# Row sums moved from the Vector engine to accumulating GpSimd DMAs, block pooling split between a folded buffer and the image, bands resized

A Trainium2 kernel in raw Bass, reviewed for correctness before it was run.

## The reference

~~~python
import numpy as np
import jax
import jax.numpy as jnp
def _softmax(x, axis=-1):
    return jax.nn.softmax(x, axis=axis)
def _gelu(x):
    return jax.nn.gelu(x, approximate=True)
def _silu(x):
    return jax.nn.silu(x)
def _sigmoid(x):
    return jax.nn.sigmoid(x)
def _layernorm(x, axis=-1, eps=1e-5):
    m = jnp.mean(x, axis=axis, keepdims=True)
    v = jnp.var(x, axis=axis, keepdims=True)
    return (x - m) / jnp.sqrt(v + eps)
def _scatter_add(tgt, idx, src, axis=0):
    return tgt.at[idx].add(src)
def _segment_sum(src, seg, n):
    return jax.ops.segment_sum(src, seg, n)
kernel_name = 'mk_conv_seq_d1_conv_nchw128_1a1f66'
def setup_inputs(seed: int = 0):
    np.random.seed(seed)
    _w = jnp.asarray
    def _rec_inputs():
        import jax
        import jax.numpy as jnp
        _gk = jax.random.key(seed)
        x = -0.0003957 + 1 * jax.random.normal(jax.random.fold_in(_gk, 1), (32, 128, 56, 56), jnp.float32)
        return x
    x = _rec_inputs()
    def _L0_conv_setup():
        import jax, jax.numpy as jnp
        import numpy as np
        POOL_K = 8
        THRESH = 0.05
        EPS = 1e-05
        def _round_ste(x):
            return x + jax.lax.stop_gradient(jnp.round(x) - x)
        def _quant_act_uint(x, scale, bits):
            n = 2.0 ** bits - 1.0
            return jnp.clip(_round_ste(x / scale), 0.0, n) * scale
        def _quant_weight_per_oc(w, bits):
            n = 2.0 ** (bits - 1) - 1.0
            s = jnp.max(jnp.abs(w), axis=(1, 2, 3), keepdims=True) / n
            return jnp.clip(_round_ste(w / s), -n, n) * s
        def _conv(x, w):
            return jax.lax.conv_general_dilated(x, w, window_strides=(1, 1), padding=((1, 1), (1, 1)), dimension_numbers=('NCHW', 'OIHW', 'NCHW'))
        def _predictor_mask(x):
            B, C, H, W = x.shape
            pooled = x.reshape(B, C, H // POOL_K, POOL_K, W // POOL_K, POOL_K).mean(axis=(3, 5))
            m = pooled >= THRESH
            m = jnp.repeat(jnp.repeat(m, POOL_K, axis=2), POOL_K, axis=3)
            return jax.lax.stop_gradient(m)
        key = jax.random.key(seed)
        k1, k2, k3 = jax.random.split(key, 3)
        x = jax.random.normal(k1, (32, 128, 56, 56), jnp.float32)
        w_high = jax.random.normal(k2, (128, 128, 3, 3), jnp.float32) * 0.05
        w_low = jax.random.normal(k3, (128, 128, 3, 3), jnp.float32) * 0.05
        return {'x': x, 'w_high': w_high, 'w_low': w_low, 'act_scale_high': jnp.float32(0.02), 'act_scale_low': jnp.float32(0.04)}
    _L0_conv_all = _L0_conv_setup()
    _L0_conv_in = {k: v for k, v in _L0_conv_all.items() if k in ('w_high', 'w_low', 'act_scale_high', 'act_scale_low', )}
    del _L0_conv_all
    return {
        "x": x,
        "L0_conv_w_high": _L0_conv_in["w_high"],
        "L0_conv_w_low": _L0_conv_in["w_low"],
        "L0_conv_act_scale_high": _L0_conv_in["act_scale_high"],
        "L0_conv_act_scale_low": _L0_conv_in["act_scale_low"],
    }
def reference(x, L0_conv_w_high, L0_conv_w_low, L0_conv_act_scale_high, L0_conv_act_scale_low):
    import jax
    import jax.numpy as jnp
    def _L0_conv_ref(x, w_high, w_low, act_scale_high, act_scale_low):
        import jax, jax.numpy as jnp
        import numpy as np
        POOL_K = 8
        THRESH = 0.05
        EPS = 1e-05
        def _round_ste(x):
            return x + jax.lax.stop_gradient(jnp.round(x) - x)
        def _quant_act_uint(x, scale, bits):
            n = 2.0 ** bits - 1.0
            return jnp.clip(_round_ste(x / scale), 0.0, n) * scale
        def _quant_weight_per_oc(w, bits):
            n = 2.0 ** (bits - 1) - 1.0
            s = jnp.max(jnp.abs(w), axis=(1, 2, 3), keepdims=True) / n
            return jnp.clip(_round_ste(w / s), -n, n) * s
        def _conv(x, w):
            return jax.lax.conv_general_dilated(x, w, window_strides=(1, 1), padding=((1, 1), (1, 1)), dimension_numbers=('NCHW', 'OIHW', 'NCHW'))
        def _predictor_mask(x):
            B, C, H, W = x.shape
            pooled = x.reshape(B, C, H // POOL_K, POOL_K, W // POOL_K, POOL_K).mean(axis=(3, 5))
            m = pooled >= THRESH
            m = jnp.repeat(jnp.repeat(m, POOL_K, axis=2), POOL_K, axis=3)
            return jax.lax.stop_gradient(m)
        mask = _predictor_mask(x)
        x_high = jnp.where(mask, x, EPS)
        x_low = jnp.where(mask, EPS, x)
        y_high = _conv(_quant_act_uint(x_high, act_scale_high, 8), _quant_weight_per_oc(w_high, 8))
        y_low = _conv(_quant_act_uint(x_low, act_scale_low, 4), _quant_weight_per_oc(w_low, 4))
        return y_high + y_low
    def _gn(v, G=32, eps=1e-5):
        B_, C_, H_, W_ = v.shape
        g = v.reshape(B_, G, C_ // G, H_, W_)
        m = jnp.mean(g, axis=(2, 3, 4), keepdims=True)
        s = jnp.var(g, axis=(2, 3, 4), keepdims=True)
        return ((g - m) / jnp.sqrt(s + eps)).reshape(v.shape)
    def _ln_c(v, eps=1e-6):
        m = jnp.mean(v, axis=1, keepdims=True)
        s = jnp.var(v, axis=1, keepdims=True)
        return (v - m) / jnp.sqrt(s + eps)
    def _ln_t(v, eps=1e-5):
        m = jnp.mean(v, axis=-1, keepdims=True)
        s = jnp.var(v, axis=-1, keepdims=True)
        return (v - m) / jnp.sqrt(s + eps)
    def _to_tokens(v):
        B_, C_, H_, W_ = v.shape
        return v.reshape(B_, C_, H_ * W_).transpose(0, 2, 1)
    def _from_tokens(t, like):
        B_, C_, H_, W_ = like.shape
        return t.transpose(0, 2, 1).reshape(B_, C_, H_, W_)
    x = _L0_conv_ref(x, L0_conv_w_high, L0_conv_w_low, L0_conv_act_scale_high, L0_conv_act_scale_low)
    return x
_drawn_inputs = setup_inputs
def setup_inputs(seed=0):
    import zlib
    import numpy as np
    out = dict(_drawn_inputs(seed))
    spreads = {}
    factors = {}
    for name, (base, spread) in spreads.items():
        noise = np.random.default_rng([zlib.crc32(name.encode()), seed]).standard_normal(out[name].shape)
        drawn = base * np.exp(spread * noise) if base else spread * noise
        out[name] = jnp.asarray(drawn.astype(out[name].dtype))
    for name, factor in factors.items():
        out[name] = (out[name] * factor).astype(out[name].dtype)
    return out
~~~

## The kernel before

This version passed the check below.

~~~python
from contextlib import ExitStack
import concourse.bass as bass
from concourse import mybir
ALU = mybir.AluOpType
ACT = mybir.ActivationFunctionType
AX = mybir.AxisListType
F32 = mybir.dt.float32
F16 = mybir.dt.float16
I16 = mybir.dt.int16
POOL = 8
THRESH = 0.05
EPS = 1e-5
TAPS = 9
BITS = {"h": (8, 8), "l": (4, 4)}
def conv_program(nc, x, w_high, w_low, scales, y):
    B, C, H, W = x.shape
    OC = w_high.shape[0]
    P = 128
    assert C == P and OC == P and H == 56 and W == 56 and B % 2 == 0 and B >= 6
    BY, BX = H // POOL, W // POOL
    HW = H * W
    PITCH = W + 2
    EVEN = (H // 2 + 1) * PITCH + 4
    PLANE = 2 * EVEN
    PAIRS = H // 2
    BAND = ((0, 8), (8, 6), (14, 6), (20, 8))
    BANDS = len(BAND)
    N_MAX = 8 * W
    assert N_MAX <= 512 and sum(count for _, count in BAND) == PAIRS
    SUMS = PAIRS * PITCH + 2
    CUT = (0, 3, BY)
    PART = [(CUT[q], CUT[q + 1]) for q in range(2)]
    FAST = (2, 3)
    FAST_AT = BAND[FAST[0]][0]
    FAST_PAIRS = PAIRS - FAST_AT
    FAST_SUMS = FAST_PAIRS * PITCH + 2
    G1, G0, G21, G01, G2, GP, GM = range(0, 21, 3)
    MATS = 21
    FIRST_MATS = 15
    BORDERS = 8
    TILES = 3
    xd = x.rearrange("b c h w -> b c (h w)")
    yd = y.rearrange("b c h w -> b c (h w)")
    with ExitStack() as ctx:
        def sb(name, shape, dt):
            return ctx.enter_context(nc.sbuf_tensor(name, shape, dt))
        def sem(name):
            return ctx.enter_context(nc.semaphore(name))
        psum = ctx.enter_context(nc.psum_tensor("psum", [P, 8, 512], F32))
        BANK = [{"A": 4 * s, "B": 4 * s + 1, "T": 4 * s + 2,
                 "M0": 4 * s, "M3": 4 * s + 1, "M1": 4 * s + 2, "M2": 4 * s + 3} for s in range(2)]
        xbuf = [sb(f"xbuf{p}", [P, HW], F32) for p in range(2)]
        ybuf = [sb(f"ybuf{p}", [P, HW], F32) for p in range(2)]
        rounded = {k: [sb(f"rounded_{k}{p}", [P, HW], I16) for p in range(2)] for k in "hl"}
        clipped = {k: sb(f"clipped_{k}", [P, HW], F16) for k in "hl"}
        planes = [sb(f"planes{p}", [P, 2, PLANE], F16) for p in range(2)]
        plane = {k: [planes[p][:, j, :] for p in range(2)] for j, k in enumerate("lh")}
        rowsums = [sb(f"rowsums{p}", [P, 2, SUMS], F16) for p in range(2)]
        rowsum = {k: [rowsums[p][:, j, :] for p in range(2)] for j, k in enumerate("lh")}
        outer = [sb(f"outer{p}", [P, 2, 2, FAST_SUMS], F16) for p in range(2)]
        inner = [sb(f"inner{p}", [P, 2, FAST_SUMS], F16) for p in range(2)]
        halves = [sb(f"halves{p}", [P, BY, POOL // 2 * W], F32) for p in range(2)]
        pooled = sb("pooled", [P, BY * BX], F32)
        chosen = sb("chosen", [P, BY * BX], F16)
        mask = {k: [sb(f"mask_{k}{p}", [P, BY, W], F16) for p in range(2)] for k in "hl"}
        shared = [sb(f"shared{s}", [P, N_MAX], F32) for s in range(2)]
        middle = {b: sb(f"middle{b}", [P, 2, BAND[b][1] * W], F32) for b in FAST}
        neg_out_scale = sb("neg_out_scale", [P, 1], F32)
        wraw = {k: sb(f"wraw_{k}", [P, TAPS, C], F32) for k in "hl"}
        wint = sb("wint", [P, TAPS, C], I16)
        wq = {k: sb(f"wq_{k}", [P, TAPS, C], F16) for k in "hl"}
        wT = {k: sb(f"wT_{k}", [P, MATS, OC], F16) for k in "hl"}
        ident = {v: sb(f"ident{j}", [P, P], F16) for j, v in enumerate((1.0, -1.0, 0.5, -0.5))}
        zero = sb("zero", [P, 1], F16)
        warm = sb("warm", [P, 1], F16)
        act_scales_sb = sb("act_scales", [P, 2], F32)
        act_scale = {k: act_scales_sb[:, j:j + 1] for j, k in enumerate("lh")}
        inv_act = {k: sb(f"inv_act_{k}", [P, 1], F32) for k in "hl"}
        eps_int = {k: sb(f"eps_int_{k}", [P, 1], I16) for k in "hl"}
        q_eps = {k: sb(f"q_eps_{k}", [P, 1], F32) for k in "hl"}
        neg_q_eps = {k: sb(f"neg_q_eps_{k}", [P, 1], F32) for k in "hl"}
        w_max = {k: sb(f"w_max_{k}", [P, 1], F32) for k in "hl"}
        w_scale = {k: sb(f"w_scale_{k}", [P, 1], F32) for k in "hl"}
        w_inv = {k: sb(f"w_inv_{k}", [P, 1], F32) for k in "hl"}
        ones = sb("ones", [P, 1], F16)
        one = sb("one", [P, 1], F32)
        out_scale = {k: sb(f"out_scale_{k}", [P, 1], F32) for k in "hl"}
        inv_high = sb("inv_high", [P, 1], F32)
        ratio = sb("ratio", [P, 1], F32)
        eps_sum = {k: sb(f"eps_sum_{k}", [P, 1], F32) for k in "hl"}
        bias_part = {k: sb(f"bias_part_{k}", [P, 1], F32) for k in "hl"}
        bias = sb("bias", [P, 1], F32)
        s_scales = sem("scales_loaded")
        s_w = {k: sem(f"w_loaded_{k}") for k in "hl"}
        s_ident = sem("ident_ready")
        s_chain = {e: sem(f"setup_chain_{e}") for e in ("vector", "gpsimd")}
        s_w_inv = {k: sem(f"w_inv_ready_{k}") for k in "hl"}
        s_act = sem("act_scales_ready")
        s_border = [sem(f"borders_ready{p}") for p in range(2)]
        s_w_sum = {k: sem(f"w_sum_ready_{k}") for k in "hl"}
        s_eps_sum = {k: sem(f"eps_sum_ready_{k}") for k in "hl"}
        s_out_scales = sem("out_scales_ready")
        s_ratio = sem("ratio_ready")
        s_bias = sem("bias_ready")
        s_wq = {k: sem(f"wq_ready_{k}") for k in "hl"}
        s_wt = {k: sem(f"w_transposed_{k}") for k in "hl"}
        s_wT = {k: sem(f"wT_ready_{k}") for k in "hl"}
        s_x_start = sem("x_start_loaded")
        s_x = [sem(f"x_loaded{p}") for p in range(2)]
        s_pooled = sem("x_pooled")
        s_chosen = sem("blocks_chosen")
        s_mask = {k: sem(f"mask_ready_{k}") for k in "hl"}
        s_round = {k: sem(f"rounded_ready_{k}") for k in "hl"}
        s_clip = {k: sem(f"clipped_ready_{k}") for k in "hl"}
        s_plane = {k: sem(f"plane_ready_{k}") for k in "hl"}
        s_outer = sem("outer_differences_ready")
        s_inner = sem("inner_differences_ready")
        s_middle = sem("middle_sums_ready")
        s_neg = sem("neg_out_scale_ready")
        s_rowsum = {k: sem(f"rowsum_ready_{k}") for k in "hl"}
        s_half = sem("upper_halves_landed")
        s_halves = sem("halves_landed")
        s_low = sem("low_product")
        s_low_inner = sem("low_inner_products")
        s_scaled = sem("low_scaled")
        s_scaled_inner = sem("low_inner_scaled")
        s_high = sem("high_product")
        s_shared = sem("shared_ready")
        s_out = sem("y_rows_ready")
        s_stored = [sem(f"y_stored{p}") for p in range(2)]
        block = ctx.enter_context(nc.Block())
        def rows(flat, at, stride, count):
            return bass.AP(flat.tensor, flat.offset + at, [list(flat.ap[0]), [stride, count], [1, W]])
        PRODUCTS = {"T": ((None, G1),), "A": ((0, G0), (2, G21)), "B": ((1, G01), (3, G2)),
                    "M1": ((None, GP),), "M2": (("d1-d2", GM),), "M0": (("d0-d2", G0),), "M3": (("d3-d1", G2),)}
        def moving(k, p, band, row, dx):
            t0, count = BAND[band]
            j = "lh".index(k)
            if row == "d1-d2":
                return rows(inner[p][:, j, :], (t0 - FAST_AT) * PITCH + 1 + dx, PITCH, count)
            if row in ("d0-d2", "d3-d1"):
                return rows(outer[p][:, j, int(row == "d0-d2"), :], (t0 - FAST_AT) * PITCH + 1 + dx, PITCH, count)
            if row is None:
                return rows(rowsum[k][p], t0 * PITCH + 1 + dx, PITCH, count)
            return rows(plane[k][p], (1 - row % 2) * EVEN + (t0 + row // 2) * PITCH + 1 + dx, PITCH, count)
        def columns(band):
            return BAND[band][1] * W
        def fast_index(n, band):
            return len(FAST) * (n - 1) + FAST.index(band)
        def prepared(n, q=1):
            return n + 1 + q
        def first_image(n):
            return isinstance(n, int) and n == 0
        def fast(n, band):
            return band in FAST and not first_image(n)
        def early(n):
            return isinstance(n, int) and n < 2
        def over_images(eng, body):
            body(0, 0, 2)
            body(0, 1, 2)
            with eng.Fori(1, B // 2 - 1) as i:
                body(i, 0, 2)
                body(i, 1, 2)
            body(B // 2 - 1, 0, 1)
            body(B // 2 - 1, 1, 0)
        SUMMED = {}
        for dx in range(3):
            SUMMED[G1 + dx] = ((3 + dx, 1.0),)
            SUMMED[G0 + dx] = ((dx, 1.0),)
            SUMMED[G2 + dx] = ((6 + dx, 1.0),)
            SUMMED[G21 + dx] = ((6 + dx, 1.0), (3 + dx, -1.0))
            SUMMED[G01 + dx] = ((dx, 1.0), (3 + dx, -1.0))
            SUMMED[GP + dx] = ((dx, 0.5), (3 + dx, 0.5), (6 + dx, 0.5))
            SUMMED[GM + dx] = ((dx, 0.5), (3 + dx, -0.5), (6 + dx, 0.5))
        PER_BANK = 4
        TURNS = ((0, 2 * PER_BANK), (2 * PER_BANK, FIRST_MATS), (FIRST_MATS, MATS))
        MIDDLE_BANKS = {"l": (0, 1), "h": (3, 7)}
        w_sum = {"l": psum[:, 3, 0:1], "h": psum[:, 7, 0:1]}
        def turned(k, t):
            if t < FIRST_MATS:
                return psum[:, 4 + t // PER_BANK, t % PER_BANK * OC:(t % PER_BANK + 1) * OC]
            at = (t - FIRST_MATS) % 3 * OC
            return psum[:, MIDDLE_BANKS[k][(t - FIRST_MATS) // 3], at:at + OC]
        def setup_link(eng, name):
            count = [0]
            def link(ins):
                count[0] += 1
                ins.then_inc(s_chain[name], 1)
                eng.wait_ge(s_chain[name], count[0])
            return link
        @block.sync
        def _(sp):
            cut = PART[0][1] * POOL * W
            sp.dma_start(act_scales_sb[:, :], scales).then_inc(s_scales, 16)
            sp.dma_start(wraw["l"][:, :, :], w_low).then_inc(s_w["l"], 16)
            sp.dma_start(xbuf[0][:, 0:cut], xd[0, :, 0:cut]).then_inc(s_x_start, 16)
            sp.dma_start(wraw["h"][:, :, :], w_high).then_inc(s_w["h"], 16)
            sp.dma_start(xbuf[0][:, cut:HW], xd[0, :, cut:HW]).then_inc(s_x[0], 16)
            sp.dma_start(xbuf[1][:, :], xd[1, :, :]).then_inc(s_x[1], 16)
            def value(n, v):
                return v if isinstance(n, int) else sp.snap(v)
            def load_after(i, p):
                n = 2 * i + p
                sp.wait_ge(s_pooled, value(n, prepared(n)))
                sp.wait_ge(s_round["l"], value(n, 2 * n + 2))
                sp.wait_ge(s_round["h"], value(n, 2 * n + 2))
                sp.dma_start(xbuf[p][:, :], xd[bass.ds(2 * i + p + 2, 1), :, :].rearrange("b c n -> (b c) n")
                             ).then_inc(s_x[p], 16)
            half = 2 * BAND[2][0] * W
            PARTS = ((0, half), (half, HW))
            def store(i, p, part):
                n = 2 * i + p
                a, b = PARTS[part]
                sp.wait_ge(s_out, 8 * n + 4 * part + 4)
                sp.dma_start(yd[bass.ds(n, 1), :, a:b].rearrange("b c n -> (b c) n"), ybuf[p][:, a:b]
                             ).then_inc(s_stored[p], 16)
            load_after(0, 0)
            load_after(0, 1)
            def step(i, p, load=True):
                store(i, p, 0)
                if load:
                    load_after(i + 1, p)
                store(i, p, 1)
            step(0, 0)
            step(0, 1)
            with sp.Fori(1, B // 2 - 2) as i:
                step(i, 0)
                step(i, 1)
            for i in range(B // 2 - 2, B // 2):
                step(i, 0, load=False)
                step(i, 1, load=False)
            sp.wait_ge(s_stored[0], 32 * (B // 2))
            sp.wait_ge(s_stored[1], 32 * (B // 2))
        @block.gpsimd
        def _(pool):
            nc.gpsimd.memset(zero[:, :], 0.0).then_inc(s_ident, 1)
            nc.gpsimd.memset(ones[:, :], 1.0).then_inc(s_ident, 1)
            nc.gpsimd.memset(one[:, :], 1.0).then_inc(s_ident, 1)
            for v in ident:
                nc.gpsimd.memset(ident[v][:, :], 0.0).then_inc(s_ident, 1)
            pool.wait_ge(s_ident, 7)
            for v in ident:
                nc.gpsimd.affine_select(out=ident[v][:, :], in_=ident[v][:, :], compare_op=ALU.not_equal, fill=v,
                                        base=0, pattern=[[-1, P]], channel_multiplier=1).then_inc(s_ident, 1)
            pool.wait_ge(s_act, 1)
            def borders(p):
                for k in "lh":
                    flat = plane[k][p]
                    last = H // 2 * PITCH
                    sides = bass.AP(flat.tensor, flat.offset + PITCH,
                                    [list(flat.ap[0]), [EVEN + PITCH, 2], [PITCH, H // 2 - 1], [1, 2]])
                    for part in (flat[:, 0:2], sides, flat[:, last:EVEN + PITCH + 2],
                                 flat[:, EVEN + last + PITCH:PLANE]):
                        shape = list(part.shape)
                        src = zero[:, :]
                        for _ in shape[2:]:
                            src = src.unsqueeze(2)
                        nc.gpsimd.tensor_scalar(part, src.to_broadcast(shape), neg_q_eps[k][:, 0:1], 1.0, ALU.add,
                                                ALU.mult).then_inc(s_border[p], 1)
            link = setup_link(pool, "gpsimd")
            borders(0)
            for k in "lh":
                pool.wait_ge(s_w_inv[k], 1)
                nc.gpsimd.tensor_tensor(out_scale[k][:, :], w_scale[k][:, :], act_scale[k], ALU.mult
                                        ).then_inc(s_out_scales, 1)
            borders(1)
            pool.wait_ge(s_out_scales, 2)
            for k in "lh":
                pool.wait_ge(s_eps_sum[k], 1)
                link(nc.gpsimd.tensor_tensor(bias_part[k][:, :], eps_sum[k][:, :], out_scale[k][:, :], ALU.mult))
            nc.gpsimd.tensor_tensor(bias[:, :], bias_part["h"][:, :], bias_part["l"][:, :], ALU.add
                                    ).then_inc(s_bias, 1)
            def block_halves(i, p):
                n = 2 * i + p
                image = xd[bass.ds(n, 1), :, :].rearrange("b c (a h r) -> (b c) a h r", h=2, r=POOL // 2 * W)
                pool.wait_ge(s_pooled, prepared(n - 2))
                nc.gpsimd.dma_start(halves[p][:, :, :], image[:, :, 0, :]).then_inc(s_half, 16)
                pool.wait_ge(s_half, 16 * (n - 1))
                nc.gpsimd.dma_start(halves[p][:, :, :], image[:, :, 1, :], accum_op=ALU.add).then_inc(s_halves, 16)
            block_halves(1, 0)
            block_halves(1, 1)
            block_halves(2, 0)
            with pool.Fori(1, B // 2 - 2) as i:
                block_halves(i + 1, 1)
                block_halves(i + 2, 0)
            block_halves(B // 2 - 1, 1)
        @block.tensor
        def _(pe):
            pe.wait_ge(s_ident, 11)
            def turn_weights(k, m):
                for t in range(*TURNS[m]):
                    parts = SUMMED[t]
                    for j, (tap, factor) in enumerate(parts):
                        last = nc.tensor.matmul(turned(k, t), wq[k][:, tap, :], ident[factor][:, :],
                                                start=(j == 0), stop=(j == len(parts) - 1))
                last.then_inc(s_wt[k], 1)
            def sum_weights(k):
                pe.wait_ge(s_wT[k], 2)
                taps = [g + dx for g in (G0, G1, G2) for dx in range(3)]
                for j, t in enumerate(taps):
                    last = nc.tensor.matmul(w_sum[k], wT[k][:, t, :], ones[:, :], start=(j == 0), stop=(j == TAPS - 1))
                last.then_inc(s_w_sum[k], 1)
            def products(k, p, band, tile):
                out = psum[:, BANK[band % 2][tile], 0:columns(band)]
                parts = [(row, mat + dx, dx) for row, mat in PRODUCTS[tile] for dx in range(3)]
                for j, (row, mat, dx) in enumerate(parts):
                    last = nc.tensor.matmul(out, wT[k][:, mat, :], moving(k, p, band, row, dx),
                                            start=(k == "l" and j == 0), stop=(j == len(parts) - 1),
                                            skip_group_check=True)
                return last
            def wait_prepared(signal, n, band):
                if first_image(n):
                    pe.wait_ge(signal, 1 if band == 0 else 2)
                elif band == 0:
                    pe.wait_ge(signal, prepared(n))
            def low(n, p, band):
                g = BANDS * n + band
                new = not (first_image(n) and band < 2)
                wait_prepared(s_rowsum["l"], n, band)
                if new:
                    pe.wait_ge(s_shared, g - 1)
                if fast(n, band):
                    if early(n):
                        pe.wait_ge(s_wT["l"], 4)
                        pe.wait_ge(s_wT["h"], 4)
                    products("l", p, band, "M1")
                    pe.wait_ge(s_inner, n)
                    products("l", p, band, "M2").then_inc(s_low_inner, 1)
                    pe.wait_ge(s_outer, n)
                    pe.wait_ge(s_out, 2 * g - 2)
                    products("l", p, band, "M0")
                    products("l", p, band, "M3").then_inc(s_low, 1)
                else:
                    products("l", p, band, "T")
                    if new:
                        pe.wait_ge(s_out, 2 * g - 2)
                    if first_image(n) and band == 0:
                        pe.wait_ge(s_wT["l"], 3)
                    products("l", p, band, "A")
                    if first_image(n) and band == 0:
                        pe.wait_ge(s_wT["l"], 4)
                    products("l", p, band, "B").then_inc(s_low, 1)
            def high(n, p, band):
                g = BANDS * n + band
                wait_prepared(s_rowsum["h"], n, band)
                if fast(n, band):
                    pe.wait_ge(s_scaled_inner, fast_index(n, band) + 1)
                    products("h", p, band, "M1").then_inc(s_high, 1)
                    products("h", p, band, "M2")
                    pe.wait_ge(s_scaled, g + 1)
                    products("h", p, band, "M0").then_inc(s_high, 1)
                    products("h", p, band, "M3").then_inc(s_high, 1)
                else:
                    pe.wait_ge(s_scaled, g + 1)
                    for tile in "TAB":
                        if first_image(n) and band == 0 and tile != "B":
                            pe.wait_ge(s_wT["h"], 1 if tile == "T" else 2)
                        products("h", p, band, tile).then_inc(s_high, 1)
            pe.wait_ge(s_wq["l"], 1)
            for m in range(3):
                turn_weights("l", m)
            def body(i, p, _):
                n = 2 * i + p
                if early(n):
                    pe.wait_ge(s_border[p], BORDERS)
                if first_image(n):
                    pe.wait_ge(s_wT["l"], 1)
                    low(n, p, 0)
                    pe.wait_ge(s_wq["h"], 1)
                    turn_weights("h", 0)
                    turn_weights("h", 1)
                    sum_weights("l")
                    high(n, p, 0)
                    sum_weights("h")
                    pe.wait_ge(s_eps_sum["h"], 1)
                    turn_weights("h", 2)
                    low(n, p, 1)
                    low(n, p, 2)
                    high(n, p, 1)
                    low(n, p, 3)
                    high(n, p, 2)
                    high(n, p, 3)
                    return
                for pair in range(BANDS // 2):
                    low(n, p, 2 * pair)
                    low(n, p, 2 * pair + 1)
                    high(n, p, 2 * pair)
                    high(n, p, 2 * pair + 1)
            over_images(pe, body)
        def elements(q):
            if q is None:
                return slice(0, HW)
            return slice(PART[q][0] * POOL * W, PART[q][1] * POOL * W)
        @block.scalar
        def _(act):
            def quantise(k, i, p, q):
                n = 2 * i + p
                if first_image(n):
                    part = elements(q)
                    if q == 0:
                        act.wait_ge(s_x_start, 16)
                    else:
                        act.wait_ge(s_x[p], 16)
                else:
                    part = slice(q * HW // 2, (q + 1) * HW // 2)
                    if q == 0:
                        act.wait_ge(s_x[p], 16 * i + 16)
                        if not early(n):
                            act.wait_ge(s_clip[k], prepared(n - 2))
                nc.scalar.activation(rounded[k][p][:, part], xbuf[p][:, part], ACT.Relu,
                                     scale=inv_act[k][:, 0:1]).then_inc(s_round[k], 1)
            def masks(n, p, q=None):
                a0, a1 = (0, BY) if q is None else PART[q]
                act.wait_ge(s_chosen, prepared(n, 1 if q is None else q))
                for k, sign, offset in (("l", -1.0, one[:, 0:1]), ("h", 1.0, 0.0)):
                    if not early(n):
                        act.wait_ge(s_plane[k], prepared(n - 2))
                    nc.scalar.activation(mask[k][p][:, a0:a1, :].rearrange("p a (b x) -> p (a b) x", x=POOL),
                                         chosen[:, a0 * BX:a1 * BX].unsqueeze(2).to_broadcast([P, (a1 - a0) * BX, POOL]),
                                         ACT.Identity, scale=sign, bias=offset).then_inc(s_mask[k], 1)
            def turned_weights(k, m):
                t0, t1 = TURNS[m]
                act.wait_ge(s_wt[k], m + 1)
                if m < 2:
                    made = psum[:, 4:8, :].rearrange("p b n -> p (b n)")[:, t0 * OC:t1 * OC]
                    nc.scalar.copy(wT[k][:, t0:t1, :].rearrange("p t o -> p (t o)"), made).then_inc(s_wT[k], 1)
                else:
                    for j, bank in enumerate(MIDDLE_BANKS[k]):
                        to = wT[k][:, t0 + 3 * j:t0 + 3 * j + 3, :].rearrange("p t o -> p (t o)")
                        nc.scalar.copy(to, psum[:, bank, 0:3 * OC]).then_inc(s_wT[k], 1)
            act.wait_ge(s_ident, 3)
            nc.scalar.activation(warm[:, :], zero[:, :], ACT.Relu)
            act.wait_ge(s_act, 1)
            quantise("l", 0, 0, 0)
            quantise("h", 0, 0, 0)
            turned_weights("l", 0)
            masks(0, 0, 0)
            turned_weights("l", 1)
            turned_weights("l", 2)
            quantise("l", 0, 0, 1)
            quantise("h", 0, 0, 1)
            def scale_banks(bank, count, band):
                banks = psum[:, bank:bank + count, 0:columns(band)]
                return nc.scalar.activation(banks, banks, ACT.Identity, scale=ratio[:, 0:1])
            def low_scaled(n, band):
                g = BANDS * n + band
                first = BANK[band % 2]["A"]
                if first_image(n) and band == 0:
                    act.wait_ge(s_ratio, 1)
                if fast(n, band):
                    inner_scaled(n, band)
                    outer_scaled(n, band)
                else:
                    act.wait_ge(s_low, g + 1)
                    scale_banks(first, 3, band).then_inc(s_scaled, 1)
            def inner_scaled(n, band):
                act.wait_ge(s_low_inner, fast_index(n, band) + 1)
                scale_banks(BANK[band % 2]["M1"], 2, band).then_inc(s_scaled_inner, 1)
            def outer_scaled(n, band):
                act.wait_ge(s_low, BANDS * n + band + 1)
                scale_banks(BANK[band % 2]["M0"], 2, band).then_inc(s_scaled, 1)
            def shared_tile(n, band):
                g = BANDS * n + band
                if first_image(n) and band == 0:
                    act.wait_ge(s_bias, 1)
                act.wait_ge(s_high, TILES * g + 1)
                nc.scalar.activation(shared[band % 2][:, 0:columns(band)], psum[:, BANK[band % 2]["T"], 0:columns(band)],
                                     ACT.Identity, bias=bias[:, 0:1], scale=out_scale["h"][:, 0:1]
                                     ).then_inc(s_shared, 1)
            def body(i, p, ahead):
                n = 2 * i + p
                def eps_weights(k):
                    act.wait_ge(s_w_sum[k], 1)
                    nc.scalar.activation(eps_sum[k][:, :], w_sum[k], ACT.Identity, scale=q_eps[k][:, 0:1]
                                         ).then_inc(s_eps_sum[k], 1)
                if first_image(n):
                    low_scaled(n, 0)
                    turned_weights("h", 0)
                    turned_weights("h", 1)
                    eps_weights("l")
                    masks(0, 0, 1)
                    eps_weights("h")
                    quantise("l", 0, 1, 0)
                    shared_tile(n, 0)
                    quantise("l", 0, 1, 1)
                    low_scaled(n, 1)
                    low_scaled(n, 2)
                    shared_tile(n, 1)
                    masks(1, 1)
                    for q in range(2):
                        quantise("h", 0, 1, q)
                    low_scaled(n, 3)
                    shared_tile(n, 2)
                    shared_tile(n, 3)
                    for q in range(2):
                        quantise("l", 1, 0, q)
                    turned_weights("h", 2)
                    return
                if early(n):
                    low_scaled(n, 0)
                    quantise("h", 1, 0, 0)
                    low_scaled(n, 1)
                    quantise("h", 1, 0, 1)
                    shared_tile(n, 0)
                    masks(2, 0)
                    shared_tile(n, 1)
                    quantise("l", 1, 1, 0)
                    low_scaled(n, 2)
                    quantise("l", 1, 1, 1)
                    inner_scaled(n, 3)
                    shared_tile(n, 2)
                    outer_scaled(n, 3)
                    shared_tile(n, 3)
                    for q in range(2):
                        quantise("h", 1, 1, q)
                    return
                if ahead > 0:
                    masks(n + 1, 1 - p)
                if ahead > 1:
                    quantise("l", i + 1, p, 0)
                low_scaled(n, 0)
                if ahead > 1:
                    quantise("l", i + 1, p, 1)
                low_scaled(n, 1)
                shared_tile(n, 0)
                if ahead > 1:
                    quantise("h", i + 1, p, 0)
                shared_tile(n, 1)
                if ahead > 1:
                    quantise("h", i + 1, p, 1)
                low_scaled(n, 2)
                inner_scaled(n, 3)
                shared_tile(n, 2)
                outer_scaled(n, 3)
                shared_tile(n, 3)
            over_images(act, body)
        @block.vector
        def _(dve):
            link = setup_link(dve, "vector")
            def act_scales():
                dve.wait_ge(s_scales, 16)
                for k in "lh":
                    top = 2.0 ** BITS[k][0] - 1.0
                    link(nc.vector.reciprocal(inv_act[k][:, :], act_scale[k]))
                    link(nc.vector.tensor_scalar(eps_int[k][:, :], inv_act[k][:, :], EPS, 0.0, ALU.mult, ALU.max))
                    link(nc.vector.tensor_scalar(q_eps[k][:, :], eps_int[k][:, :], top, None, ALU.min))
                    last = nc.vector.tensor_scalar(neg_q_eps[k][:, :], q_eps[k][:, :], -1.0, None, ALU.mult)
                    if k == "l":
                        link(last)
                    else:
                        last.then_inc(s_act, 1)
            def weights(k):
                dve.wait_ge(s_w[k], 16)
                link(nc.vector.tensor_reduce(w_max[k][:, :], wraw[k][:, :, :].rearrange("p t c -> p (t c)"), AX.X,
                                             ALU.max, apply_absolute_value=True))
                link(nc.vector.tensor_scalar(w_scale[k][:, :], w_max[k][:, :], 1.0 / (2.0 ** (BITS[k][1] - 1) - 1.0),
                                             None, ALU.mult))
                nc.vector.reciprocal(w_inv[k][:, :], w_scale[k][:, :]).then_inc(s_w_inv[k], 1)
                dve.wait_ge(s_w_inv[k], 1)
                top = 2.0 ** (BITS[k][1] - 1) - 1.0
                link(nc.vector.tensor_scalar(wint[:, :, :], wraw[k][:, :, :], w_inv[k][:, 0:1], None, ALU.mult))
                nc.vector.tensor_scalar(wq[k][:, 0:TAPS, :], wint[:, :, :], top, -top,
                                        ALU.min, ALU.max).then_inc(s_wq[k], 1)
            def low_ratio():
                dve.wait_ge(s_out_scales, 2)
                link(nc.vector.reciprocal(inv_high[:, :], out_scale["h"][:, :]))
                nc.vector.tensor_tensor(ratio[:, :], out_scale["l"][:, :], inv_high[:, :], ALU.mult
                                        ).then_inc(s_ratio, 1)
                nc.vector.tensor_scalar(neg_out_scale[:, :], out_scale["h"][:, :], -1.0, None, ALU.mult
                                        ).then_inc(s_neg, 1)
            def pool_blocks(i, p, q=None):
                n = 2 * i + p
                a0, a1 = (0, BY) if q is None else PART[q]
                if early(n):
                    if first_image(n) and q == 0:
                        dve.wait_ge(s_x_start, 16)
                    else:
                        dve.wait_ge(s_x[p], 16 * i + 16)
                    blocks = xbuf[p][:, elements(q)].rearrange("p (a y b x) -> p a b y x", y=POOL, b=BX, x=POOL)
                else:
                    dve.wait_ge(s_halves, 16 * (n - 1))
                    blocks = halves[p][:, :, :].rearrange("p a (y b x) -> p a b y x", b=BX, x=POOL)
                nc.vector.tensor_reduce(pooled[:, a0 * BX:a1 * BX].rearrange("p (a b) -> p a b", b=BX), blocks,
                                        AX.XY, ALU.add).then_inc(s_pooled, 1)
            def choose(n, q=None):
                a0, a1 = (0, BY) if q is None else PART[q]
                dve.wait_ge(s_pooled, prepared(n, 1 if q is None else q))
                if not first_image(n):
                    for k in "hl":
                        dve.wait_ge(s_mask[k], prepared(n - 1))
                nc.vector.tensor_scalar(chosen[:, a0 * BX:a1 * BX], pooled[:, a0 * BX:a1 * BX], 1.0 / POOL ** 2, THRESH,
                                        ALU.mult, ALU.is_ge).then_inc(s_chosen, 1)
            def clip(k, n, p, q=None):
                dve.wait_ge(s_round[k], 2 * n + 2 if q is None else q + 1)
                nc.vector.tensor_scalar(clipped[k][:, elements(q)], rounded[k][p][:, elements(q)],
                                        2.0 ** BITS[k][0] - 1.0, q_eps[k][:, 0:1], ALU.min, ALU.subtract
                                        ).then_inc(s_clip[k], 1)
            def apply_mask(k, n, p, q=None):
                a0, a1 = (0, BY) if q is None else PART[q]
                dve.wait_ge(s_clip[k], prepared(n, 1 if q is None else q))
                dve.wait_ge(s_mask[k], prepared(n, 1 if q is None else q))
                if not early(n):
                    dve.wait_ge(s_high, TILES * BANDS * (n - 1))
                flat = plane[k][p]
                to = bass.AP(flat.tensor, flat.offset + a0 * POOL // 2 * PITCH + 2,
                             [list(flat.ap[0]), [PITCH, (a1 - a0) * POOL // 2], [EVEN + PITCH, 2], [1, W]])
                nc.vector.tensor_tensor(
                    to, clipped[k][:, elements(q)].rearrange("p (r s w) -> p r s w", s=2, w=W),
                    mask[k][p][:, a0:a1, :].unsqueeze(2).to_broadcast([P, a1 - a0, POOL, W]),
                    ALU.mult).then_inc(s_plane[k], 1)
            def row_sums(k, n, p, q=None):
                a0, a1 = (0, BY) if q is None else PART[q]
                at, size = a0 * POOL // 2 * PITCH, (a1 - a0) * POOL // 2 * PITCH + 2
                if early(n):
                    dve.wait_ge(s_border[p], BORDERS)
                dve.wait_ge(s_plane[k], prepared(n, 1 if q is None else q))
                flat = plane[k][p]
                nc.vector.tensor_tensor(rowsum[k][p][:, at:at + size], flat[:, at:at + size],
                                        flat[:, EVEN + PITCH + at:EVEN + PITCH + at + size], ALU.add
                                        ).then_inc(s_rowsum[k], 1)
            def inner_differences(n, p):
                at = FAST_AT * PITCH
                for k in "lh":
                    dve.wait_ge(s_plane[k], prepared(n))
                nc.vector.tensor_tensor(inner[p][:, :, :], planes[p][:, :, at:at + FAST_SUMS],
                                        planes[p][:, :, EVEN + PITCH + at:EVEN + PITCH + at + FAST_SUMS],
                                        ALU.subtract).then_inc(s_inner, 1)
            def outer_differences(n, p):
                at = FAST_AT * PITCH
                for k in "lh":
                    dve.wait_ge(s_plane[k], prepared(n))
                def pick(first, second):
                    both = planes[p][:, :, :]
                    return bass.AP(both.tensor, both.offset + at + first,
                                   [list(both.ap[0]), list(both.ap[1]), [second - first, 2], [1, FAST_SUMS]])
                nc.vector.tensor_tensor(outer[p][:, :, :, :], pick(PITCH, EVEN), pick(0, EVEN + PITCH), ALU.subtract
                                        ).then_inc(s_outer, 1)
            def y_rows(p, band, e):
                t0, count = BAND[band]
                return rows(ybuf[p][:, :], (2 * t0 + e) * W, 2 * W, count)
            def tile(band, name):
                return psum[:, BANK[band % 2][name], 0:columns(band)]
            def by_rows(flat):
                return flat.rearrange("p (t w) -> p t w", w=W)
            def out_rows(n, p, band):
                g = BANDS * n + band
                common = [shared[band % 2][:, 0:columns(band)] for _ in range(2)]
                dve.wait_ge(s_shared, g + 1)
                if fast(n, band):
                    f = fast_index(n, band)
                    dve.wait_ge(s_high, TILES * g + 2)
                    for e, scale in enumerate((neg_out_scale, out_scale["h"])):
                        nc.vector.scalar_tensor_tensor(middle[band][:, e, :], tile(band, "M2"), scale[:, 0:1],
                                                       common[e], ALU.mult, ALU.add).then_inc(s_middle, 1)
                    common = [middle[band][:, e, :] for e in range(2)]
                for e in range(2):
                    dve.wait_ge(s_high, TILES * g + 2 + e)
                    if fast(n, band):
                        dve.wait_ge(s_middle, 2 * f + 1 + e)
                    nc.vector.scalar_tensor_tensor(y_rows(p, band, e), by_rows(tile(band, "AB"[e])),
                                                   out_scale["h"][:, 0:1], by_rows(common[e]), ALU.mult, ALU.add
                                                   ).then_inc(s_out, 1)
            act_scales()
            weights("l")
            pool_blocks(0, 0, 0)
            choose(0, 0)
            clip("l", 0, 0, 0)
            apply_mask("l", 0, 0, 0)
            row_sums("l", 0, 0, 0)
            weights("h")
            low_ratio()
            clip("h", 0, 0, 0)
            apply_mask("h", 0, 0, 0)
            row_sums("h", 0, 0, 0)
            pool_blocks(0, 0, 1)
            choose(0, 1)
            for k in "lh":
                clip(k, 0, 0, 1)
            for k in "lh":
                apply_mask(k, 0, 0, 1)
                row_sums(k, 0, 0, 1)
            def body(i, p, ahead):
                n = 2 * i + p
                m, mp = n + 1, 1 - p
                if first_image(n):
                    out_rows(n, p, 0)
                    pool_blocks(0, 1)
                    choose(1)
                    out_rows(n, p, 1)
                    clip("l", m, mp)
                    apply_mask("l", m, mp)
                    row_sums("l", m, mp)
                    clip("h", m, mp)
                    out_rows(n, p, 2)
                    apply_mask("h", m, mp)
                    row_sums("h", m, mp)
                    out_rows(n, p, 3)
                    return
                if early(n):
                    pool_blocks(1, 0)
                    choose(2)
                    inner_differences(n, p)
                    outer_differences(n, p)
                    clip("l", m, mp)
                    clip("h", m, mp)
                    out_rows(n, p, 0)
                    apply_mask("l", m, mp)
                    out_rows(n, p, 1)
                    apply_mask("h", m, mp)
                    for k in "lh":
                        row_sums(k, m, mp)
                    inner_differences(m, mp)
                    outer_differences(m, mp)
                    out_rows(n, p, 2)
                    pool_blocks(1, 1)
                    choose(3)
                    out_rows(n, p, 3)
                    return
                if ahead > 0:
                    clip("l", m, mp)
                    clip("h", m, mp)
                    apply_mask("l", m, mp)
                    apply_mask("h", m, mp)
                    row_sums("l", m, mp)
                if not early(n):
                    dve.wait_ge(s_stored[p], 32 * i)
                out_rows(n, p, 0)
                if ahead > 0:
                    row_sums("h", m, mp)
                    inner_differences(m, mp)
                out_rows(n, p, 1)
                if ahead > 0:
                    outer_differences(m, mp)
                if ahead > 1:
                    pool_blocks(i + 1, p)
                    choose(n + 2)
                out_rows(n, p, 2)
                out_rows(n, p, 3)
            over_images(dve, body)
def kernel(x, L0_conv_w_high, L0_conv_w_low, L0_conv_act_scale_high, L0_conv_act_scale_low):
    import numpy as np
    import concourse.bacc as bacc
    from concourse.bass_utils import run_bass_kernel_spmd
    nc = bacc.Bacc("TRN2", target_bir_lowering=False, num_devices=1)
    arrays, args = {}, []
    for name, a in (("x", x), ("w_high", L0_conv_w_high), ("w_low", L0_conv_w_low),
                    ("scales", np.tile(np.stack([L0_conv_act_scale_low, L0_conv_act_scale_high]), (128, 1)))):
        if a.ndim == 4 and name != "x":
            a = np.transpose(a, (0, 2, 3, 1)).reshape(a.shape[0], TAPS, a.shape[1])
        a = np.ascontiguousarray(a)
        arrays[name] = a
        args.append(nc.dram_tensor(name, a.shape, mybir.dt.from_np(a.dtype), kind="ExternalInput").ap())
    b, _, h, w = arrays["x"].shape
    y = nc.dram_tensor("y", (b, arrays["w_high"].shape[0], h, w), F32, kind="ExternalOutput").ap()
    conv_program(nc, *args, y)
    result = run_bass_kernel_spmd(nc, [arrays], core_ids=[0])
    return result.results[0]["y"]
~~~

## The change

The change takes work off the Vector engine. For images 3 onward the fp16 row sums of the even and odd planes are built by a GpSimd DMA copy followed by an accumulating DMA, so `planes` and `rowsums` become single tensors that a loop register can index by image parity. Pooling now folds only the first three block rows by DMA and reduces the other four straight from `xbuf`. The middle bands become 5 and 7 row pairs, so the two fast bands cover 15 of the 28 pairs.

~~~diff
--- before.py
+++ after.py
@@ -22,9 +22,9 @@
     PITCH = W + 2
     EVEN = (H // 2 + 1) * PITCH + 4
     PLANE = 2 * EVEN
     PAIRS = H // 2
-    BAND = ((0, 8), (8, 6), (14, 6), (20, 8))
+    BAND = ((0, 8), (8, 5), (13, 7), (20, 8))
     BANDS = len(BAND)
     N_MAX = 8 * W
     assert N_MAX <= 512 and sum(count for _, count in BAND) == PAIRS
     SUMS = PAIRS * PITCH + 2
@@ -52,15 +52,18 @@
         xbuf = [sb(f"xbuf{p}", [P, HW], F32) for p in range(2)]
         ybuf = [sb(f"ybuf{p}", [P, HW], F32) for p in range(2)]
         rounded = {k: [sb(f"rounded_{k}{p}", [P, HW], I16) for p in range(2)] for k in "hl"}
         clipped = {k: sb(f"clipped_{k}", [P, HW], F16) for k in "hl"}
-        planes = [sb(f"planes{p}", [P, 2, PLANE], F16) for p in range(2)]
+        all_planes = sb("planes", [P, 2, 2, PLANE], F16)
+        planes = [all_planes[:, p, :, :] for p in range(2)]
         plane = {k: [planes[p][:, j, :] for p in range(2)] for j, k in enumerate("lh")}
-        rowsums = [sb(f"rowsums{p}", [P, 2, SUMS], F16) for p in range(2)]
-        rowsum = {k: [rowsums[p][:, j, :] for p in range(2)] for j, k in enumerate("lh")}
+        all_rowsums = sb("rowsums", [P, 2, 2, SUMS], F16)
+        rowsum = {k: [all_rowsums[:, p, j, :] for p in range(2)] for j, k in enumerate("lh")}
         outer = [sb(f"outer{p}", [P, 2, 2, FAST_SUMS], F16) for p in range(2)]
         inner = [sb(f"inner{p}", [P, 2, FAST_SUMS], F16) for p in range(2)]
         halves = [sb(f"halves{p}", [P, BY, POOL // 2 * W], F32) for p in range(2)]
+        FOLD = 3
+        halves = sb("halves", [P, 2, FOLD, POOL // 2 * W], F32)
         pooled = sb("pooled", [P, BY * BX], F32)
         chosen = sb("chosen", [P, BY * BX], F16)
         mask = {k: [sb(f"mask_{k}{p}", [P, BY, W], F16) for p in range(2)] for k in "hl"}
         shared = [sb(f"shared{s}", [P, N_MAX], F32) for s in range(2)]
@@ -117,9 +120,12 @@
         s_inner = sem("inner_differences_ready")
         s_middle = sem("middle_sums_ready")
         s_neg = sem("neg_out_scale_ready")
         s_rowsum = {k: sem(f"rowsum_ready_{k}") for k in "hl"}
+        s_rows_copied = {k: sem(f"row_sums_begun_{k}") for k in "hl"}
+        s_rows_summed = {k: sem(f"row_sums_landed_{k}") for k in "hl"}
         s_half = sem("upper_halves_landed")
+        s_folded = sem("folded_pooled")
         s_halves = sem("halves_landed")
         s_low = sem("low_product")
         s_low_inner = sem("low_inner_products")
         s_scaled = sem("low_scaled")
@@ -269,22 +275,47 @@
                 pool.wait_ge(s_eps_sum[k], 1)
                 link(nc.gpsimd.tensor_tensor(bias_part[k][:, :], eps_sum[k][:, :], out_scale[k][:, :], ALU.mult))
             nc.gpsimd.tensor_tensor(bias[:, :], bias_part["h"][:, :], bias_part["l"][:, :], ALU.add
                                     ).then_inc(s_bias, 1)
-            def block_halves(i, p):
-                n = 2 * i + p
-                image = xd[bass.ds(n, 1), :, :].rearrange("b c (a h r) -> (b c) a h r", h=2, r=POOL // 2 * W)
-                pool.wait_ge(s_pooled, prepared(n - 2))
-                nc.gpsimd.dma_start(halves[p][:, :, :], image[:, :, 0, :]).then_inc(s_half, 16)
-                pool.wait_ge(s_half, 16 * (n - 1))
-                nc.gpsimd.dma_start(halves[p][:, :, :], image[:, :, 1, :], accum_op=ALU.add).then_inc(s_halves, 16)
-            block_halves(1, 0)
-            block_halves(1, 1)
-            block_halves(2, 0)
-            with pool.Fori(1, B // 2 - 2) as i:
-                block_halves(i + 1, 1)
-                block_halves(i + 2, 0)
-            block_halves(B // 2 - 1, 1)
+            def begin_row_sums(k, m, p):
+                j = "lh".index(k)
+                pool.wait_ge(s_plane[k], prepared(m))
+                nc.gpsimd.dma_start(all_rowsums[:, bass.ds(p, 1), j, :], all_planes[:, bass.ds(p, 1), j, 0:SUMS]
+                                    ).then_inc(s_rows_copied[k], 16)
+            def add_row_sums(k, m, p):
+                j = "lh".index(k)
+                pool.wait_ge(s_rows_copied[k], 16 * (m - 2))
+                nc.gpsimd.dma_start(all_rowsums[:, bass.ds(p, 1), j, :],
+                                    all_planes[:, bass.ds(p, 1), j, EVEN + PITCH:EVEN + PITCH + SUMS],
+                                    accum_op=ALU.add).then_inc(s_rows_summed[k], 16)
+            def image_halves(m):
+                image = xd[bass.ds(m, 1), :, 0:FOLD * POOL * W]
+                return image.rearrange("b c (a h r) -> (b c) a h r", h=2, r=POOL // 2 * W)
+            def begin_halves(m, p):
+                pool.wait_ge(s_pooled, prepared(m - 2))
+                nc.gpsimd.dma_start(halves[:, bass.ds(p, 1), :, :], image_halves(m)[:, :, 0, :]).then_inc(s_half, 16)
+            def add_halves(m, p):
+                pool.wait_ge(s_half, 16 * (m - 3))
+                nc.gpsimd.dma_start(halves[:, bass.ds(p, 1), :, :], image_halves(m)[:, :, 1, :], accum_op=ALU.add
+                                    ).then_inc(s_halves, 16)
+            for p in range(2):
+                pool.wait_ge(s_border[p], BORDERS)
+            begin_halves(4, 0)
+            add_halves(4, 0)
+            with pool.Fori(3, B - 2) as m:
+                p = m % 2
+                begin_row_sums("l", m, p)
+                begin_halves(m + 2, p)
+                begin_row_sums("h", m, p)
+                add_row_sums("l", m, p)
+                add_row_sums("h", m, p)
+                add_halves(m + 2, p)
+            with pool.Fori(B - 2, B) as m:
+                p = m % 2
+                begin_row_sums("l", m, p)
+                begin_row_sums("h", m, p)
+                add_row_sums("l", m, p)
+                add_row_sums("h", m, p)
         @block.tensor
         def _(pe):
             pe.wait_ge(s_ident, 11)
             def turn_weights(k, m):
@@ -307,17 +338,22 @@
                     last = nc.tensor.matmul(out, wT[k][:, mat, :], moving(k, p, band, row, dx),
                                             start=(k == "l" and j == 0), stop=(j == len(parts) - 1),
                                             skip_group_check=True)
                 return last
-            def wait_prepared(signal, n, band):
+            def wait_prepared(k, n, band):
                 if first_image(n):
-                    pe.wait_ge(signal, 1 if band == 0 else 2)
+                    pe.wait_ge(s_rowsum[k], 1 if band == 0 else 2)
+                elif band == 0 and early(n):
+                    pe.wait_ge(s_rowsum[k], prepared(n))
+                elif band == 0 and isinstance(n, int):
+                    pe.wait_ge(s_rows_summed[k], 16 * (n - 2))
                 elif band == 0:
-                    pe.wait_ge(signal, prepared(n))
+                    pe.wait_ge(s_rowsum[k], prepared(2))
+                    pe.wait_ge(s_rows_summed[k], 16 * (n - 2))
             def low(n, p, band):
                 g = BANDS * n + band
                 new = not (first_image(n) and band < 2)
-                wait_prepared(s_rowsum["l"], n, band)
+                wait_prepared("l", n, band)
                 if new:
                     pe.wait_ge(s_shared, g - 1)
                 if fast(n, band):
                     if early(n):
@@ -341,9 +377,9 @@
                         pe.wait_ge(s_wT["l"], 4)
                     products("l", p, band, "B").then_inc(s_low, 1)
             def high(n, p, band):
                 g = BANDS * n + band
-                wait_prepared(s_rowsum["h"], n, band)
+                wait_prepared("h", n, band)
                 if fast(n, band):
                     pe.wait_ge(s_scaled_inner, fast_index(n, band) + 1)
                     products("h", p, band, "M1").then_inc(s_high, 1)
                     products("h", p, band, "M2")
@@ -570,22 +606,28 @@
                                         ).then_inc(s_neg, 1)
             def pool_blocks(i, p, q=None):
                 n = 2 * i + p
                 a0, a1 = (0, BY) if q is None else PART[q]
-                if early(n):
-                    if first_image(n) and q == 0:
-                        dve.wait_ge(s_x_start, 16)
-                    else:
-                        dve.wait_ge(s_x[p], 16 * i + 16)
-                    blocks = xbuf[p][:, elements(q)].rearrange("p (a y b x) -> p a b y x", y=POOL, b=BX, x=POOL)
+                if first_image(n) and q == 0:
+                    dve.wait_ge(s_x_start, 16)
                 else:
-                    dve.wait_ge(s_halves, 16 * (n - 1))
-                    blocks = halves[p][:, :, :].rearrange("p a (y b x) -> p a b y x", b=BX, x=POOL)
-                nc.vector.tensor_reduce(pooled[:, a0 * BX:a1 * BX].rearrange("p (a b) -> p a b", b=BX), blocks,
-                                        AX.XY, ALU.add).then_inc(s_pooled, 1)
+                    dve.wait_ge(s_x[p], 16 * i + 16)
+                if not (isinstance(n, int) and n < 4):
+                    dve.wait_ge(s_halves, 16 * (n - 3))
+                    nc.vector.tensor_reduce(
+                        pooled[:, 0:FOLD * BX].rearrange("p (a b) -> p a b", b=BX),
+                        halves[:, p, :, :].rearrange("p a (y b x) -> p a b y x", b=BX, x=POOL), AX.XY, ALU.add
+                        ).then_inc(s_folded, 1)
+                    a0 = FOLD
+                nc.vector.tensor_reduce(
+                    pooled[:, a0 * BX:a1 * BX].rearrange("p (a b) -> p a b", b=BX),
+                    xbuf[p][:, a0 * POOL * W:a1 * POOL * W].rearrange("p (a y b x) -> p a b y x", y=POOL, b=BX, x=POOL),
+                    AX.XY, ALU.add).then_inc(s_pooled, 1)
             def choose(n, q=None):
                 a0, a1 = (0, BY) if q is None else PART[q]
                 dve.wait_ge(s_pooled, prepared(n, 1 if q is None else q))
+                if not (isinstance(n, int) and n < 4):
+                    dve.wait_ge(s_folded, n - 3)
                 if not first_image(n):
                     for k in "hl":
                         dve.wait_ge(s_mask[k], prepared(n - 1))
                 nc.vector.tensor_scalar(chosen[:, a0 * BX:a1 * BX], pooled[:, a0 * BX:a1 * BX], 1.0 / POOL ** 2, THRESH,
@@ -708,26 +750,24 @@
                     out_rows(n, p, 1)
                     apply_mask("h", m, mp)
                     for k in "lh":
                         row_sums(k, m, mp)
-                    inner_differences(m, mp)
-                    outer_differences(m, mp)
                     out_rows(n, p, 2)
                     pool_blocks(1, 1)
                     choose(3)
                     out_rows(n, p, 3)
+                    inner_differences(m, mp)
+                    outer_differences(m, mp)
                     return
                 if ahead > 0:
                     clip("l", m, mp)
                     clip("h", m, mp)
                     apply_mask("l", m, mp)
                     apply_mask("h", m, mp)
-                    row_sums("l", m, mp)
                 if not early(n):
                     dve.wait_ge(s_stored[p], 32 * i)
                 out_rows(n, p, 0)
                 if ahead > 0:
-                    row_sums("h", m, mp)
                     inner_differences(m, mp)
                 out_rows(n, p, 1)
                 if ahead > 0:
                     outer_differences(m, mp)
~~~

## The check

The check is the build for the chip, then a run in the instruction-level simulator with its race detector on. The run must end, and the outputs must be finite and agree with the reference within bounds. The ways it can end:

A. it passes
B. a data race: two accesses to the same memory (SBUF, PSUM or DRAM) that nothing orders, a PSUM bank conflict among them
C. a semaphore race: a wait that different increments can meet, or an increment or clear that is not ordered with a wait and can change what the wait sees
D. deadlock or hang: instructions wait on each other for ever, whether the build finds the cycle, the simulator stops, or the run times out
E. NaN or inf turns up in an output or on the way
F. wrong values: finite, but they differ from the reference by more than the check allows
G. a read of memory that was never written or still holds another tile's data, or an access out of bounds
H. the build refuses the kernel: no space, an operand or instruction that the hardware rules do not allow, or a check of the builder such as low-precision accumulation
I. the chip stops the program with an error

## The review, before the run

**Row sum buffers, the largest change.** `begin_row_sums(k, m, p)` overwrites what PE read for image m-2.
- It waits `s_plane[k]` at `prepared(m)`. `apply_mask(k, m)` had already waited `s_high` at 12(m-1), so every product of images up to m-2 is done.
- The add waits `s_rows_copied[k]` at 16(m-2), which is 16 at m=3, the first copy.
- PE waits `s_rows_summed[k]` at 16(n-2). The two loops cover m=3..29 and 30..31, so the last wait, 16·29, is met exactly.
- Images 0 to 2 still use DVE: 2+1+1 increments, matching `prepared(2)` = 4. At n=2 the DMA wait is for 0 and passes.

**Planes read by the DMAs.** `apply_mask(k, m+2)` overwrites them after `s_high` reaches 12(m+1). PE cannot produce that before waiting on both adds of image m, and each add follows its copy. Borders are covered by `pool.wait_ge(s_border[p], BORDERS)`. The A and B tiles read the planes directly; that order now runs through `s_plane`, the DMA and `s_rows_summed`.

**Two adds on one semaphore.** Add m+1 could be issued before PE waits for add m. Between them GpSimd waits for a later copy on the same queue. The earlier `s_halves` had the same begin, wait, add structure with alternating buffers, and that version passed.

**Halves.**
- Image 4 gives `s_half` 16, and image m+2 waits 16(m-1), so m=3 waits 32. `s_halves` at 16(n-3) and `s_folded` at n-3 both start at n=4.
- Reuse waits `s_pooled`, incremented by the second reduction. The folded reduction precedes it on the same in-order engine. The old code already relies on this: PE's M2 is covered by M0's increment.
- `choose` waits on both reductions before reading `pooled`.

**xbuf.** DVE now reads it for every image. `pool_blocks` waits `s_x[p]` at `16 * i + 16`, and the refill waits `s_pooled` at `prepared(n)`.

**Deadlock.** DVE body n needs the folded halves of n+2. GpSimd iteration n supplies them from planes made in DVE body n-1 and pooling from body n-2. For n ≥ 3, the load of n+2 is issued in SP step n-2, which needs rounding of image n from ACT body n-2. There is no cycle. Moving the image 2 differences after `out_rows(1, 3)` is safe, since only PE on image 2 needs them.

**Bands and PSUM.** 8+5+7+8 = 28. `FAST_AT` is 13 and `FAST_SUMS` is 872; band 3's last element is index 870. The first store covers 26 rows, exactly bands 0 and 1. The widest tile is 448 columns, so it fits one bank. M2's early write is covered by the `s_out` wait two bands before.

**Numerics.** The fp16 sums are integers up to 510, which are exact. Pooling stays fp32; only the summation order near the threshold moves.

**Build.**
- The old `halves0` and `halves1` are still allocated, wasting 12,544 bytes. The total is about 209.3 kB per partition. The Trainium skill's SBUF page gives about 208 KiB usable (212,992 bytes), so it fits with about 3.6 kB to spare.
- `halves[:, bass.ds(p, 1), :, :]` is [128,1,3,224] against a [128,3,224] source. Counts match, and the accepted `apply_mask` already mixes [P,28,2,56] with [P,7,8,56], so strict shape equality is not required there.
- Register-indexed SBUF slices, `m % 2` and an fp16 accumulating DMA are new here. The DMA page ties accumulation to GpSimd, which is used.

The place that deserves the least trust is the new GpSimd DMA block: build rules for dynamic SBUF operands first, then two adds sharing a semaphore.

A 0.70, B 0.07, C 0.05, D 0.03, E 0.01, F 0.03, G 0.01, H 0.09, I 0.01

Forecast: A.

## The result

The version passed the check. It also gave the right result on a Trainium2 chip.

## Which parts matter

Each of these was run through the same check:

- the change without its part at lines 273 to 319 (from `def block_halves(i, p):`) of the kernel before: was refused by the build ("AssertionError: in_.size() = 200704, out.size() = 1344 in_.shape = (128, 7, 224), out.shape = (2, 3, 224) /   line 765, in kernel: conv_program(nc, *args, y) /   line 240, in conv_program: @block.gpsimd")

## Why

The pass shows that the build accepted the kernel and that the race detector found nothing. The line-by-line ordering below is read from the code.

**`all_rowsums` against PE.** `begin_row_sums(k, m, p)` overwrites the slot PE read for image m-2. It first runs `pool.wait_ge(s_plane[k], prepared(m))`. Behind that increment, `apply_mask` had waited `dve.wait_ge(s_high, TILES * BANDS * (n - 1))`. With n = m that is 12(m-1), so images 0 to m-2 are finished.

**Copy, then add, then PE.** The add runs only after `pool.wait_ge(s_rows_copied[k], 16 * (m - 2))`, which is 16 for image 3, the first copy. PE waits `pe.wait_ge(s_rows_summed[k], 16 * (n - 2))`. The loops `Fori(3, B - 2)` and `Fori(B - 2, B)` cover images 3 to 31, so there are 29 adds per k, and image 31 waits for exactly 16·29. Image 2 waits for 0 and is covered by `pe.wait_ge(s_rowsum[k], prepared(2))`, which is 4 from DVE's 2+1+1. A PE wait of 16(n-1) would ask for 16·30 at the end and hang (not run). Dropping the copy wait would let the add read bytes the copy has not landed (not run).

**Two adds on one semaphore.** PE may not yet have waited for add m when add m+1 is issued. Add m+1 first waits for copy m+1, queued after add m. The Trainium skill's page "DMA: Bandwidth & Descriptors" says that a completion increment lands only after all earlier writes of that DMA engine, and that all 16 engines post one for a GpSimd DMA. A full count for copy m+1 therefore means add m has landed. The `s_halves` adds follow the same shape.

**`all_planes` reuse.** `apply_mask(k, m+2)` waits until image m is finished on PE. For m ≥ 3, PE needed both adds of image m for that, and each add followed its copy. The borders are covered by `pool.wait_ge(s_border[p], BORDERS)`.

**`halves` reuse.** In iteration m, `begin_halves(m + 2, p)` follows `begin_row_sums("l", m, p)`. That call's `s_plane` wait leads back through `s_mask` and `s_chosen` to `dve.wait_ge(s_folded, n - 3)` for image m. The folded reduction of the slot has therefore completed by explicit semaphores, in addition to the `s_pooled` wait.

**No cycle.** For n from 2 to 29, DVE body n pools image n+2. Image 4's fold precedes the loop. Later folds come from GpSimd iteration n, which needs planes from DVE body n-1 and pooling from body n-2.

**Bands and numbers.** 8+5+7+8 = 28, the first store covers 26 rows (bands 0 and 1), and the widest tile is 448 columns. With the given scales `q_eps` rounds to 0, so row sums are integers up to 510, exact in fp16 on either engine.

**The left-out run.** Without the new GpSimd part, the old `halves[p][:, :, :]` indexes the partition dimension of the rebound `halves`, giving "out.shape = (2, 3, 224)", and the build refuses it. This shows that the GpSimd part and the new `halves` belong together. It tests no ordering, because nothing ran.

The evidence does not show which waits are strictly necessary, how much slack each has, or whether the change is faster.

## On a chip

This version also gave the right result on a Trainium2 chip, but a single right result does not exercise every timing. One point exposed to real DMA timing is the pair of adds sharing `s_rows_summed`; its safety rests on the completion ordering stated in the Trainium skill's DMA page and on the copy wait in `add_row_sums`.

## The review in hindsight

The forecast was right. The deciding step was counting the copies, adds and waits from image 3 to image 31, and following `s_plane` back to `s_high` for the row sum slots and `s_high` back to the two adds for the planes.

Two suspicions were closed more weakly than the code allows. For the pair of adds the review named the wait for a later copy on the same queue, but not what that wait proves, and it leaned on the earlier `s_halves`, which "had the same begin, wait, add structure". The firmer ground is that a full count for the later copy implies the earlier add has landed.

For `halves` the review leaned on "the same in-order engine". An explicit chain exists through `begin_row_sums("l", m, p)`, `s_plane`, `s_mask`, `s_chosen` and `s_folded`.

For the [128,1,3,224] against [128,3,224] operands it argued from `apply_mask`, which is a Vector instruction and not a DMA. The passing build settles that case.

## What to carry to other kernels

When a sum moves from an engine to a copy and an accumulating DMA, check at least these orders: source written before the DMAs read it, copy landed before add, add landed before its reader, last reader before the next copy, and both DMA reads before the source is overwritten. Where two DMAs share a semaphore and a wait is for the earlier one's count alone, look for a wait that proves the earlier one has fully landed before the later one is issued. When a list of tensors becomes one tensor under the same name, check every old index: in the left-out run the leftover `halves[p]` selected a partition, and the build refused it because the sizes differed.
